# A change to a kernel

A Trainium2 kernel in raw Bass. Each change is traced through the code before it is run; then its result is given, and at the end why.

## The inputs

From the reference program:

~~~python
kernel_name = 'mk_gnn_ffn_d4_gnn_r32_7aec33'
~~~

The reference program's inputs, by name, type and shape:

~~~text
x: float32 [3125, 256]
src: int32 [53125]
dst: int32 [53125]
edge_attr_3: float32 [53125, 3]
edge_weight: float32 [53125]
L0_gnn_W_neigh: float32 [256, 256]
L0_gnn_W_self: float32 [256, 256]
L0_gnn_b_self: float32 [256]
L0_ffn_attention_mask: float32 [8, 1, 1, 128]
L0_ffn_wr: float32 [256, 1]
L0_ffn_br: float32 [1]
L0_ffn_w1: float32 [256, 1024]
L0_ffn_b1: float32 [1024]
L0_ffn_w2: float32 [1024, 256]
L0_ffn_b2: float32 [256]
L1_gnn_W: float32 [256, 256]
L1_gnn_a_src: float32 [8, 32]
L1_gnn_a_dst: float32 [8, 32]
L1_gnn_edge_W: float32 [256, 3]
L1_gnn_edge_b: float32 [256]
L1_gnn_bias: float32 [256]
L1_ffn_gate_w: float32 [256, 8]
L1_ffn_gate_b: float32 [8]
L1_ffn_w1: float32 [8, 256, 1024]
L1_ffn_b1: float32 [8, 1024]
L1_ffn_w2: float32 [8, 1024, 256]
L1_ffn_b2: float32 [8, 256]
L2_gnn_weight_l: float32 [256, 256]
L2_gnn_bias_l: float32 [256]
L2_gnn_weight_r: float32 [256, 256]
L2_gnn_bias_r: float32 [256]
L2_ffn_gamma: float32 [256]
L2_ffn_beta: float32 [256]
L2_ffn_Wr: float32 [256, 8]
L2_ffn_br: float32 [8]
L2_ffn_W1: float32 [8, 256, 512]
L2_ffn_b1: float32 [8, 512]
L2_ffn_W2: float32 [8, 512, 256]
L2_ffn_b2: float32 [8, 256]
L3_gnn_W1: float32 [256, 128]
L3_gnn_b1: float32 [128]
L3_gnn_W2: float32 [128, 256]
L3_gnn_b2: float32 [256]
L3_ffn_W1: float32 [256, 1024]
L3_ffn_b1: float32 [1024]
L3_ffn_Wg: float32 [1024, 8]
L3_ffn_bg: float32 [8]
L3_ffn_Wd: float32 [8, 1024, 256]
L3_ffn_bd: float32 [8, 256]
~~~

## The kernel

This version passes the check below. Parts that the changes do not touch are left out, as marked.

~~~python
import concourse.bass as bass
from concourse import mybir
from concourse.bass import ds
from contextlib import ExitStack
F32, I32, U32 = mybir.dt.float32, mybir.dt.int32, mybir.dt.uint32
ALU, ACT, AX = mybir.AluOpType, mybir.ActivationFunctionType, mybir.AxisListType
P = 128
NODES, D = 3125, 256
EDGES = 53125
NT = 26
ROWS = NT * P
FULL = NODES // P
# ... lines 13 to 20 left out
LANES = 4
BF16 = mybir.dt.bfloat16
ST = 25
SRC = ST * P
BANKS = 7
REGS = 32
CELLS = BANKS * 512
TC = ET // 4
WT = CELLS // P
class Core:
    pass
def tensors(nc, g, stack):
    def sb(name, shape, dt=F32):
        return stack.enter_context(nc.sbuf_tensor(g.tag + name, shape, dt))
# ... lines 35 to 54 left out
    g.counts = nc.dram_tensor("edge_counts", (SRC * CELLS, 1), BF16).ap()
    g.counts_in = [nc.alloc_semaphore(f"counts_in{k}") for k in range(LANES)]
    g.share_cell, g.shares = sb("share_cell", [P, ET], I32), sb("shares", [P, ET])
    g.weights = nc.dram_tensor("edge_weights", (CELLS * SRC, 1), F32).ap()
    g.weights_in = [nc.alloc_semaphore(f"weights_in{k}") for k in range(LANES)]
# ... lines 60 to 62 left out
        sem = lambda n: nc.alloc_semaphore(g.tag + n)
# ... lines 64 to 72 left out
        block = stack.enter_context(nc.Block(g.tag + "load_graph"))
        @block.sync
        def _(sp):
            sp.dma_start(g.dstc[:, :], a.dst_cols).then_inc(idx_loaded, 16)
            sp.dma_start(g.srcc[:, 0:ET], a.src_cols).then_inc(idx_loaded, 16)
            sp.wait_ge(x_cleared, 1)
            for lo, hi, piece in zip(g.x_cuts, g.x_cuts[1:], g.x_in):
                sp.dma_start(g.x[:, lo:hi, :], a.x[lo * P:hi * P, :].rearrange("(t p) d -> p t d", p=P)).then_inc(piece, 16)
            sp.dma_start(g.x[0:REST, FULL, :], a.x[FULL * P:NODES, :]).then_inc(g.x_in[-1], 16)
        @block.gpsimd
        def _(pool):
            nc.gpsimd.memset(g.ident[:, :], 0.0).then_inc(ident0, 1)
            nc.gpsimd.iota(g.iota[:, :], [[1, 2 * P]], base=0, channel_multiplier=0,
                           allow_small_or_imprecise_dtypes=True).then_inc(consts, 1)
            nc.gpsimd.iota(g.node_id[:, :], [[P, NT]], base=0, channel_multiplier=1,
                           allow_small_or_imprecise_dtypes=True).then_inc(consts, 1)
            pool.wait_ge(ident0, 1)
            nc.gpsimd.affine_select(out=g.ident[:, :], in_=g.ident[:, :], compare_op=ALU.not_equal, fill=1.0,
                                    base=0, pattern=[[-1, P]], channel_multiplier=1).then_inc(consts, 1)
# ... lines 92 to 110 left out
        def _(pe):
            pe.wait_ge(win, 2)
            pe.wait_ge(consts, 7)
            nc.tensor.matmul(g.ps[0][:, 0:ET], g.ones[0:1, :], first[0:1, :, :].rearrange("o p k -> o (p k)"), start=True, stop=True).then_inc(win_sum, 1)
def landed(eng, lanes, t):
    eng.wait_ge(lanes[t % LANES], 16 * (t // LANES + 1))
def place_counts(nc, g, pool, lo, hi):
    for t in range(lo, hi):
        if t >= LANES:
            landed(pool, g.counts_in, t - LANES)
        nc.gpsimd.indirect_dma_start(g.counts, bass.IndirectOffsetOnAxis(ap=g.cell[:, t:t + 1].bitcast(U32), axis=0),
                                     g.repeats[:, t:t + 1], None).then_inc(g.counts_in[t % LANES], 16)
def place_weights(nc, g, pool, lo, hi):
    for t in range(lo, hi):
        if t >= LANES:
            landed(pool, g.weights_in, t - LANES)
        nc.gpsimd.indirect_dma_start(g.weights, bass.IndirectOffsetOnAxis(ap=g.share_cell[:, t:t + 1].bitcast(U32), axis=0),
                                     g.shares[:, t:t + 1], None).then_inc(g.weights_in[t % LANES], 16)
# ... lines 129 to 134 left out
        sem = lambda n: nc.alloc_semaphore(g.tag + n)
        stat, aggr, root, inv, shifted, normed, scaled, stored = (sem("ln_" + n) for n in ("stat", "aggr", "root", "inv", "shifted", "normed", "scaled", "stored"))
        shift = stack.enter_context(nc.sbuf_tensor(g.tag + "ln_shift", [P, NT], F32))
        block = stack.enter_context(nc.Block(g.tag + "layer_norm"))
# ... lines 139 to 179 left out
        def _(sp):
            if meanwhile is not None:
                meanwhile(sp)
            by_tile = table.rearrange("(t p) d -> p t d", p=P)
            pieces = ((0, 6), (6, LN_FIRST), (LN_FIRST, 21), (21, NT))
            for lo, hi in pieces:
                sp.wait_ge(scaled, min(hi, BY_ACT))
                if hi > BY_ACT:
                    sp.wait_ge(normed, hi - BY_ACT)
                sp.dma_start(by_tile[:, lo:hi, :], g.xn[:, lo:hi, :]).then_inc(stored, 16)
            sp.wait_ge(stored, 16 * len(pieces))
# ... lines 191 to 206 left out
def turn_sums(nc, g, name, chunks, den_t=None, den=None):
    with ExitStack() as stack:
        turned, back = nc.alloc_semaphore(g.tag + name + "_turned"), [nc.alloc_semaphore(g.tag + name + f"_back{k}") for k in range(2)]
        block = stack.enter_context(nc.Block(g.tag + name + "_turn_sums"))
        W, acc = chunks * P, g.acc[:, :, :].rearrange("p t d -> p (t d)")
        @block.tensor
        def _(pe):
            for t in range(NT):
                if t >= 4:
                    pe.wait_ge(back[t % 2], (t - 4) // 2 + 1)
                for c in range(chunks):
                    last = nc.tensor.transpose(g.ps[t % 4][:, c * P:(c + 1) * P], g.acct[:, c, t * P:(t + 1) * P], g.ident[:, :])
                if den is not None:
                    last = nc.tensor.transpose(g.ps[t % 4][:, W:W + HEADS], den_t[:, t * P:(t + 1) * P], g.ident[0:HEADS, 0:HEADS])
                last.then_inc(turned, 1)
        @block.vector
        def _(dve):
            for t in range(0, NT, 2):
                dve.wait_ge(turned, t + 1)
                last = nc.vector.tensor_copy(acc[:, t * W:(t + 1) * W], g.ps[t % 4][:, 0:W])
                if den is not None:
                    last = nc.vector.tensor_copy(den[:, t, :], g.ps[t % 4][:, W:W + HEADS])
                last.then_inc(back[0], 1)
            dve.wait_ge(back[0], NT // 2)
        @block.scalar
        def _(act):
            for t in range(1, NT, 2):
                act.wait_ge(turned, t + 1)
                last = nc.scalar.activation(acc[:, t * W:(t + 1) * W], g.ps[t % 4][:, 0:W], ACT.Copy)
                if den is not None:
                    last = nc.scalar.activation(den[:, t, :], g.ps[t % 4][:, W:W + HEADS], ACT.Copy)
                last.then_inc(back[1], 1)
            act.wait_ge(back[1], NT // 2)
# ... lines 240 to 242 left out
        sem = lambda n: nc.alloc_semaphore(g.tag + name + n)
        staged = [sem(f"_staged{k}") for k in range(K)]
        turned, lhs_ready, product, used = sem("_turned"), sem("_lhs_ready"), sem("_product"), sem("_used")
        rows = stack.enter_context(nc.sbuf_tensor(g.tag + name + "_rows", [P, 2, K, chunks * P], F32))
        lhs = stack.enter_context(nc.sbuf_tensor(g.tag + name + "_lhs", [P, 2, K * chunks * P], F32))
        block = stack.enter_context(nc.Block(g.tag + name))
# ... lines 249 to 254 left out
        def _(sp):
            if meanwhile is not None:
                meanwhile(sp)
        @block.gpsimd
        def _(pool):
            if any(who == "pool" for who, f in stage):
                with nc.gpsimd.Fori(0, NT // 2) as i:
                    for s in range(2):
                        staging(pool, "pool", 2 * i + s, s)
# ... lines 264 to 296 left out
        def _(act):
            act.sem_inc(lhs_ready, 2)
            with nc.scalar.Fori(0, NT // 2) as i:
                for s in range(2):
                    t = 2 * i + s
                    staging(act, "act", t, s)
                    act.wait_ge(turned, t + 3)
                    act.wait_ge(product, t + 1)
                    nc.scalar.activation(lhs[:, s, :], g.ps[s][:, 0:K * chunks * P], ACT.Copy).then_inc(lhs_ready, 1)
# ... lines 306 to 321 left out
def load_weights(nc, g, name, pairs):
    with ExitStack() as stack:
        loaded = nc.alloc_semaphore(g.tag + name + "_loaded")
        block = stack.enter_context(nc.Block(g.tag + name + "_load"))
        @block.sync
        def _(sp):
            for dst, src in pairs:
                sp.dma_start(dst, src).then_inc(loaded, 16)
            sp.wait_ge(loaded, 16 * len(pairs))
def loads(nc, g, name, pairs):
    loaded = nc.alloc_semaphore(g.tag + name + "_loaded")
# ... lines 333 to 349 left out
        sb = lambda n, s: stack.enter_context(nc.sbuf_tensor(g.tag + n, s, F32))
# ... lines 351 to 358 left out
def layer0_sums(nc, g, a, table, w_self, b_self, inv):
    key_bytes = nc.dram_tensor("key_bytes", (3, ET * P), BF16).ap()
    with ExitStack() as stack:
        sem = lambda n: nc.alloc_semaphore(g.tag + "sum_" + n)
        sb = lambda n, s, d=F32: stack.enter_context(nc.sbuf_tensor(g.tag + "sum_" + n, s, d))
        gathered = [sem(f"gathered{u}") for u in range(U)]
        key_in = [sem(f"key_in{k}") for k in range(2)]
        zeroed, weights_in, shared = sem("weights_zeroed"), sem("weights_in"), sem("shared")
        cleared, negated, far, hot, summed, added, rows_in_, row_key, stored, step, numbered, last_seen, lined, spread, ones_cast = (sem(n) for n in (
            "cleared", "negated", "far", "hot", "tile_summed", "tile_added", "rows_in", "row_key", "stored", "step", "numbered", "last_seen", "lined", "spread", "ones_cast"))
        matched, counted, turned, lifted, product, used, done = (sem(n) for n in (
            "matched", "counted", "turned", "lifted", "product", "used", "done"))
# ... lines 371 to 382 left out
        block = stack.enter_context(nc.Block(g.tag + "sum_edges"))
# ... lines 384 to 386 left out
        def _(sp):
# ... lines 388 to 397 left out
            for c in range(NG0):
# ... lines 399 to 405 left out
                if c == 0:
                    sp.wait_ge(cleared, 2)
                sp.dma_start(*clears[c]).then_inc(zeroed, 16)
            for to, of in clears[NG0:]:
                sp.dma_start(to, of).then_inc(zeroed, 16)
            sp.wait_ge(zeroed, 16 * len(clears))
        @block.gpsimd
        def _(pool):
            nc.gpsimd.iota(own[:, :], [[1, ET]], base=NODES, channel_multiplier=0, allow_small_or_imprecise_dtypes=True).then_inc(numbered, 1)
            for t in range(ET):
                if t >= U:
                    pool.wait_ge(summed, (t - U) // 2 + 1)
                nc.gpsimd.indirect_dma_start(rows[:, t % U, :], None, table,
                                             bass.IndirectOffsetOnAxis(ap=g.srcc[:, t:t + 1].bitcast(U32), axis=0)).then_inc(gathered[t % U], 16)
        @block.tensor
        def _(pe):
# ... lines 422 to 456 left out
            for t in range(ET):
# ... lines 458 to 468 left out
                pe.wait_ge(hot, p + 1)
                if p >= 4:
                    pe.wait_ge(added, p - 3)
# ... lines 472 to 476 left out
                last.then_inc(summed, 1)
            count(NG0 - 1)
        @block.scalar
        def _(act):
            def far_from(p):
                if p >= 2:
                    act.wait_ge(hot, p - 1)
# ... lines 484 to 486 left out
                last.then_inc(far, 1)
            act.wait_ge(negated, 1)
            far_from(0)
            for t in range(ET):
                if t % 2 == 0:
# ... lines 492 to 494 left out
                    if p >= 4:
                        act.wait_ge(summed, p - 3)
                    act.wait_ge(far, p + 1)
                    nc.scalar.activation(onehot[:, p % 4, :], dist[:, p % 2, :], ACT.Relu, bias=g.ones[:, 0:1], scale=-1.0).then_inc(hot, 1)
# ... lines 499 to 503 left out
        def _(dve):
            base = [nc.vector.alloc_register(g.tag + f"sum_base{u}") for u in range(REGS)]
            nc.vector.tensor_scalar(minus_local[:, :], g.local[:, 0:ET], -1.0, None, ALU.mult).then_inc(negated, 1)
# ... lines 507 to 522 left out
            nc.vector.memset(zeros[:, :], 0.0).then_inc(cleared, 1)
            nc.vector.memset(g.acct[:, :, :], 0.0).then_inc(cleared, 1)
# ... lines 525 to 540 left out
            nc.vector.scalar_tensor_tensor(out=low_cell[:, :], in0=srcf[:, :], scalar=float(CELLS), in1=own[:, :], op0=ALU.mult, op1=ALU.add).then_inc(step, 1)
# ... lines 542 to 556 left out
            dve.wait_ge(cleared, 2)
# ... lines 558 to 579 left out
            for t in range(ET):
# ... lines 581 to 595 left out
                dve.wait_ge(summed, p + 1)
                if p:
                    dve.wait_ge(added, p)
                nc.vector.tensor_tensor(g.acct[:, :, ds(b, 2 * P)], g.acct[:, :, ds(b, 2 * P)], sums(p), ALU.add).then_inc(added, 1)
# ... lines 600 to 607 left out
def layer0_neighbours(nc, g, w_neigh, inv):
    with ExitStack() as stack:
        product, added = nc.alloc_semaphore(g.tag + "nb_product"), nc.alloc_semaphore(g.tag + "nb_added")
        block = stack.enter_context(nc.Block(g.tag + "neighbours"))
        @block.tensor
        def _(pe):
            for t in range(NT):
                if t >= 8:
                    pe.wait_ge(added, t - 7)
                for c in range(2):
                    last = nc.tensor.matmul(g.ps[t % 8][:, 0:D], g.acct[:, c, t * P:(t + 1) * P], w_neigh[:, c, :], start=(c == 0), stop=(c == 1))
                last.then_inc(product, 1)
        @block.vector
        def _(dve):
            for t in range(NT):
                dve.wait_ge(product, t + 1)
                nc.vector.scalar_tensor_tensor(out=g.x[:, t, :], in0=g.ps[t % 8][:, 0:D], scalar=inv[:, t:t + 1], in1=g.x[:, t, :],
                                               op0=ALU.mult, op1=ALU.add).then_inc(added, 1)
            dve.wait_ge(added, NT)
class NormTurn:
    def __init__(self, nc, g, name, stack, xnt):
        self.nc, self.g, self.xnt = nc, g, xnt
        self.stat, self.aggr, self.root, self.inv, self.shifted, self.by_act, self.by_dve, self.turned, self.placed = (nc.alloc_semaphore(g.tag + name + n) for n in (
# ... lines 631 to 692 left out
def layer0_ffn(nc, g, a, table):
    scratch = nc.dram_tensor("score_scratch", (ROWS,), F32).ap()
    with ExitStack() as stack:
        sb = lambda n, s: stack.enter_context(nc.sbuf_tensor(g.tag + n, s, F32))
# ... lines 697 to 703 left out
        with ExitStack() as s2:
            sem = lambda n: nc.alloc_semaphore(g.tag + "mod_" + n)
            ranked, selected, hidden, active, summed, used, passed, biased, gated = (sem(n) for n in
                ("ranked", "selected", "hidden", "active", "summed", "used", "passed", "biased", "gated"))
            above, ahead, same = (s2.enter_context(nc.sbuf_tensor(g.tag + n, [P, NT], F32)) for n in ("above", "ahead", "same"))
            junk = s2.enter_context(nc.sbuf_tensor(g.tag + "rank_junk", [P, 3, ROWS], F32))
            before = s2.enter_context(nc.sbuf_tensor(g.tag + "before", [P, P], F32))
# ... lines 711 to 716 left out
            def _(pool):
                nc.gpsimd.affine_select(out=before[:, :], in_=g.ones[:, :], compare_op=ALU.is_gt, fill=0.0, base=0,
                                        pattern=[[-1, P]], channel_multiplier=1).then_inc(passed, 1)
                place_weights(nc, g, pool, 0, PLACED[0])
                for t in range(0, NT):
                    front.normed(pool, t)
                    nc.gpsimd.tensor_tensor(g.x[:, t, :], g.x[:, t, :], g.xn[:, t, :], ALU.add).then_inc(passed, 1)
                place_weights_beside(nc, g, pool, PLACED[0], PLACED[1], hidden, 5, NF * (ROWS // G))
            @block.sync
            def _(sp):
                for dst, src in weights:
                    sp.dma_start(dst, src).then_inc(loaded, 16)
                sp.wait_ge(copied, 1)
                sp.dma_start(scratch.rearrange("(t p) -> t p", p=P), score_rows[:, :]).then_inc(stored, 16)
                sp.wait_ge(stored, 16)
                sp.dma_start(srow[:, :], across(scratch)).then_inc(across_in, 16)
            @block.tensor
            def _(pe):
                pe.sem_inc(hidden, 4)
                for i in range(0, ROWS // G):
# ... lines 737 to 753 left out
                    for s in range(-(-w // P)):
# ... lines 755 to 760 left out
                        last.then_inc(summed, 1)
            @block.scalar
            def _(act):
                front.scalar(act)
                act.sem_inc(active, 4)
                act.sem_inc(summed, 2)
                act.sem_inc(used, 2)
                for i in range(0, ROWS // G):
                    w = min(G, NODES - i * G)
                    for f in range(NF):
                        act.wait_ge(hidden, NF * i + f + 5)
                        if f == 0:
                            act.wait_ge(summed, 2 * i + 2)
                        nc.scalar.activation(ht[:, f, 0:w], g.ps[f % 4][:, 0:w], ACT.Gelu_apprx_tanh,
                                             bias=b1[:, f:f + 1]).then_inc(active, 1)
                    for s in range(-(-w // P)):
                        act.wait_ge(summed, 2 * i + s + 3)
                        nc.scalar.activation(g.acc[:, ds(2 * i + s, 1), :], g.ps[4 + s][:, 0:D], ACT.Copy).then_inc(used, 1)
            @block.vector
            def _(dve):
# ... lines 781 to 826 left out
                def add_bias(t):
                    dve.wait_ge(used, t + 3)
                    nc.vector.tensor_tensor(g.acc[:, t, :], g.acc[:, t, :], b2[:, :], ALU.add).then_inc(biased, 1)
                add_bias(0)
                for t in range(ST):
                    if t + 1 < ST:
                        add_bias(t + 1)
                    dve.wait_ge(biased, t + 1)
# ... lines 835 to 848 left out
        sb = lambda n, s, d=F32: stack.enter_context(nc.sbuf_tensor(g.tag + n, s, d))
# ... lines 850 to 858 left out
        sb = lambda n, s, d=F32: stack.enter_context(nc.sbuf_tensor(g.tag + n, s, d))
# ... lines 860 to 1029 left out
def edge_scores(nc, g, hs, a, attr_parts, w_rows, htable, kept, alpha, dst_chunks, ids):
    with ExitStack() as stack:
        sem = lambda n: nc.alloc_semaphore(g.tag + "s_" + n)
# ... lines 1033 to 1035 left out
        hot, looked, encoded, relued, based, mixed, reduced, totalled, leaked = (sem(n) for n in (
            "hot", "looked_up", "encoded", "relued", "based", "mixed", "reduced", "totalled", "leaked"))
        sb = lambda n, s, d=F32: stack.enter_context(nc.sbuf_tensor(g.tag + "s_" + n, s, d))
# ... lines 1039 to 1044 left out
        block = stack.enter_context(nc.Block(g.tag + "edge_scores"))
        hflat = hs[:, :, :].rearrange("p t d -> p (t d)")
        @block.gpsimd
        def _(pool):
            for t in range(ET):
                if t >= U and t % Q == 0:
                    pool.wait_ge(put[t // Q % PARTS], 16 * (t // U))
                nc.gpsimd.indirect_dma_start(rows[:, t % U, :], None, htable,
                                             bass.IndirectOffsetOnAxis(ap=g.srcc[:, t:t + 1].bitcast(U32), axis=0)).then_inc(gathered[t % U], 16)
# ... lines 1054 to 1079 left out
        def _(pe):
            window = [nc.tensor.alloc_register(g.tag + f"pe_window{u}") for u in range(REGS)]
            for t in range(ET):
# ... lines 1083 to 1091 left out
                pe.wait_ge(hot, t + 1)
# ... lines 1093 to 1099 left out
        def _(act):
            for t in range(ET):
                act.wait_ge(encoded, t + 1)
                if t >= 4:
                    act.wait_ge(mixed, t - 3)
                nc.scalar.activation(enc[:, t % 4, :], g.ps[t % 4][:, 0:D], ACT.Relu).then_inc(relued, 1)
        @block.vector
        def _(dve):
            nc.vector.memset(edge_attr[:, :, :], 1.0).then_inc(ones_set, 1)
            def build(t):
# ... lines 1110 to 1113 left out
                nc.vector.tensor_tensor(onehot_t[:, t % 4, :, :], dst[:, t // Q % PARTS, t % Q * P:(t % Q + 1) * P].unsqueeze(1).to_broadcast([P, 2, P]),
                                        ids[:, t, :].unsqueeze(2).to_broadcast([P, 2, P]), ALU.is_equal).then_inc(hot, 1)
# ... lines 1116 to 1157 left out
def edge_softmax(nc, g, alpha, dst):
    BIG = 1e30
    by_chunk = alpha[:, :, :].rearrange("p (c i) h -> p i c h", c=CH)
    with ExitStack() as stack:
        sem = lambda n: nc.alloc_semaphore(g.tag + "m_" + n)
        sb = lambda n, s, d=F32: stack.enter_context(nc.sbuf_tensor(g.tag + n, s, d))
        turned, placed, step, diff, ends, wide, expd, shared, back, home, breaks, barred, scanned, opened = (sem(n) for n in (
            "turned", "placed", "step", "diff", "ends", "wide", "exp", "shared", "back", "home", "breaks", "barred", "scanned", "opened"))
        ordered = ordered_scores(g)
        score, fwd, bwd = sb("score_t", [P, CE]), sb("fwd", [P, CE]), sb("bwd", [P, CE])
        fresh, fresh_b = g.acct[:, 0, :], g.acct[:, 1, :]
        edge, row = sb("chunk_edge", [P, 4]), sb("chunk_edge_row", [1, 4 * P])
# ... lines 1170 to 1181 stand in the diff
        def _(pe):
            for k, (q, m) in enumerate(groups):
                if k >= 4:
                    pe.wait_ge(placed, k - 3)
                for i in range(m):
                    last = nc.tensor.transpose(g.ps[k % 4][:, i * P:(i + 1) * P], ordered[:, q + i, :], g.ident[:, :])
                last.then_inc(turned, 1)
            pe.wait_ge(ends, 1)
            for r in range(4):
                last = nc.tensor.transpose(g.ps[4][0:1, r * P:(r + 1) * P], edge[:, r:r + 1], g.ident[:, :])
# ... lines 1192 to 1285 left out
            nc.vector.tensor_scalar(fwd[:, :], cur, edge[:, 3:4], carry[:, 0:1], ALU.is_equal, ALU.mult)
            done(nc.vector.tensor_scalar(fresh[:, :], cur, edge[:, 2:3], carry[:, 1:2], ALU.is_equal, ALU.mult))
            done(nc.vector.scalar_tensor_tensor(out=bwd[:, :], in0=bwd[:, :], scalar=1e-10, in1=fwd[:, :], op0=ALU.max, op1=ALU.add))
            done(nc.vector.tensor_tensor(bwd[:, :], bwd[:, :], fresh[:, :], ALU.add))
            for k, (q, m) in enumerate(groups):
                cols = slice(q * P, (q + m) * P)
                done(nc.vector.reciprocal(bwd[:, cols], bwd[:, cols]))
                nc.vector.tensor_tensor(score[:, cols], score[:, cols], bwd[:, cols], ALU.mult).then_inc(shared, 1)
RG = 6
def weighted_sum(nc, g, kept, weight, bias):
    with ExitStack() as stack:
# ... lines 1297 to 1309 stand in the diff
            for k in range(ET // Q):
# ... lines 1311 to 1325 stand in the diff
        @block.tensor
        def _(pe):
            for p in range(PAIRS):
                pe.wait_ge(hot, p + 1)
                if p >= 4:
                    pe.wait_ge(added, p - 3)
                pe.wait_ge(weighed, p + 1)
                for c in range(2):
                    nc.tensor.matmul(sums(p)[:, c, :], part[:, p % 4, 1, c * P:(c + 1) * P], onehot[:, p % 4, P:3 * P], start=True, stop=False)
                    last = nc.tensor.matmul(sums(p)[:, c, 0:P], part[:, p % 4, 0, c * P:(c + 1) * P], onehot[:, p % 4, 0:P], start=False, stop=True)
                last.then_inc(summed, 1)
            pe.wait_ge(added, PAIRS)
            for t in range(ST):
                if t >= 4:
                    pe.wait_ge(raised, t - 3)
# ... lines 1341 to 1344 left out
        def _(act):
            def far_from(p):
                if p >= 2:
                    act.wait_ge(hot, p - 1)
# ... lines 1349 to 1351 left out
                last.then_inc(far, 1)
            act.wait_ge(negated, 1)
            far_from(0)
            for p in range(PAIRS):
                if p + 1 < PAIRS:
                    far_from(p + 1)
                if p >= 4:
                    act.wait_ge(summed, p - 3)
                act.wait_ge(far, p + 1)
                nc.scalar.activation(onehot[:, p % 4, :], dist[:, p % 2, :], ACT.Relu, bias=g.ones[:, 0:1], scale=-1.0).then_inc(hot, 1)
        @block.vector
        def _(dve):
            base = [nc.vector.alloc_register(g.tag + f"base{u}") for u in range(REGS)]
            nc.vector.tensor_scalar(minus_local[:, :], g.local[:, 0:ET], -1.0, None, ALU.mult).then_inc(negated, 1)
            nc.vector.memset(g.acct[:, :, :], 0.0).then_inc(cleared, 1)
            dve.wait_ge(cleared, 1)
            LAG = 2
            def weigh(p):
                t = 2 * p
                if p >= 4:
                    dve.wait_ge(summed, p - 3)
                if t % Q == 0:
                    dve.wait_ge(loaded[t // Q % RG], 16 * (t // Q // RG + 1))
                nc.vector.tensor_tensor(part[:, p % 4, :, :].rearrange("p k (h d) -> p (k h) d", d=HD),
                                        rows[:, t // Q % RG, t % Q:t % Q + 2, :].rearrange("p k (h d) -> p (k h) d", d=HD),
                                        weight[:, t:t + 2, :].rearrange("p k h -> p (k h)").unsqueeze(2).to_broadcast([P, 2 * HEADS, HD]), ALU.mult).then_inc(weighed, 1)
            for p in range(LAG):
                weigh(p)
            for p in range(PAIRS):
# ... lines 1381 to 1386 left out
                dve.wait_ge(summed, p + 1)
                if p:
                    dve.wait_ge(added, p)
                nc.vector.tensor_tensor(g.acct[:, :, ds(b, 2 * P)], g.acct[:, :, ds(b, 2 * P)], sums(p), ALU.add).then_inc(added, 1)
            dve.wait_ge(biased, ST)
            for t in range(ST):
                dve.wait_ge(turned, t + 1)
                nc.vector.tensor_tensor(g.x[:, t, :], g.x[:, t, :], g.ps[4 + t % 4][:, 0:D], ALU.add).then_inc(raised, 1)
            dve.wait_ge(raised, ST)
# ... lines 1396 to 1398 left out
def route(nc, g, name, logits, picks, capacity, slots, r, src, table, place=None):
    with ExitStack() as stack:
        sem = lambda n: nc.alloc_semaphore(g.tag + name + n)
        sb = lambda n, s, d=F32: stack.enter_context(nc.sbuf_tensor(g.tag + name + n, s, d))
        step, masks, counted, shifted, expd, table_stored, sorted_hot, scaled_hot, inverted, idled = (sem(n) for n in (
            "_step", "_masks", "_counted", "_shifted", "_exp", "_table_stored", "_sorted_hot", "_scaled_hot", "_inverted", "_idled"))
        T, S = r.tiles, 5 if r.weighs else 2
# ... lines 1406 to 1420 left out
        block = stack.enter_context(nc.Block(g.tag + name))
# ... lines 1422 to 1424 left out
        def _(sp):
            if table is None:
                return
            sp.dma_start(table.rearrange("(t p) d -> p t d", p=P), src[:, :, :]).then_inc(table_stored, 16)
            sp.wait_ge(table_stored, 16)
# ... lines 1430 to 1443 left out
        def _(pe):
            pe.wait_ge(counted, 1)
            nc.tensor.matmul(g.ps[0][:, 0:NT * E], upto[:, :], every[:, :, :].rearrange("p t e -> p (t e)"), start=True, stop=True)
            nc.tensor.matmul(g.ps[1][:, 0:NT * E], g.ones[:, :], every[:, :, :].rearrange("p t e -> p (t e)"), start=True, stop=True).then_inc(counted, 1)
            for k in range(picks):
                pe.wait_ge(sorted_hot, (S + 1) * (k + 1))
                pe.wait_ge(scaled_hot, k + 1)
                for t in range(NT):
                    last = nc.tensor.matmul(g.ps[2][:, 0:S * T], hot_place[k][:, t, :], sets[k][:, t, :],
                                            start=(k == 0 and t == 0), stop=(k == picks - 1 and t == NT - 1))
            last.then_inc(inverted, 1)
        @block.scalar
        def _(act):
            act.wait_ge(shifted, 1)
            if picks == 1:
                nc.scalar.activation(expt[:, :, :], tmp[:, :, :], ACT.Exp).then_inc(expd, 1)
            else:
                nc.scalar.activation(z[:, :], z[:, :], ACT.Exp).then_inc(expd, 1)
            for k in range(picks):
                act.wait_ge(sorted_hot, (S + 1) * k + 1)
                nc.scalar.activation(sets[k][:, :, T:2 * T], hot_tile[k][:, :, :], ACT.Copy, scale=g.node_id[:, 0:1]).then_inc(scaled_hot, 1)
        @block.vector
        def _(dve):
# ... lines 1467 to 1521 left out
            for k in range(picks):
# ... lines 1523 to 1542 left out
                hot = [P, NT, T]
                nc.vector.tensor_tensor(hot_tile[k][:, :, :], g.iota[:, 0:T].unsqueeze(1).to_broadcast(hot),
                                        tile_f[:, :].unsqueeze(2).to_broadcast(hot), ALU.is_equal).then_inc(sorted_hot, 1)
# ... lines 1546 to 1549 left out
                nc.vector.tensor_tensor(sets[k][:, :, 0:T], hot_tile[k][:, :, :],
                                        g.iota[:, k * NT + 1:(k + 1) * NT + 1].unsqueeze(2).to_broadcast(hot), ALU.mult).then_inc(sorted_hot, 1)
                if r.weighs:
# ... lines 1553 to 1556 left out
                    for j in range(3):
                        nc.vector.tensor_tensor(sets[k][:, :, (2 + j) * T:(3 + j) * T], hot_tile[k][:, :, :],
                                                parts[:, j, :].unsqueeze(2).to_broadcast(hot), ALU.mult).then_inc(sorted_hot, 1)
# ... lines 1560 to 1574 left out
def new_route(nc, g, stack, name, picks, rows, weighs=False):
    r = Route()
    sb = lambda n, s, d=F32: stack.enter_context(nc.sbuf_tensor(g.tag + name + n, s, d))
# ... lines 1578 to 1580 left out
    r.back = nc.dram_tensor(g.tag + name + "_back", (picks * ROWS + rows, D), F32).ap()
# ... lines 1582 to 1591 left out
def collect_rows(nc, g, name, r, picks, held, out=None):
    G = 4
    with ExitStack() as stack:
        sem = lambda n: nc.alloc_semaphore(g.tag + name + n)
        chunks = [(lo, min(lo + G, NT)) for lo in range(0, NT, G)]
        back_in, added, out_stored = [sem(f"_back_in{c}") for c in range(len(chunks))], sem("_added"), sem("_out_stored")
        block = stack.enter_context(nc.Block(g.tag + name + "_collect"))
        @block.sync
        def _(sp):
# ... lines 1601 to 1605 left out
            for lo, hi in chunks:
                sp.wait_ge(added, min(hi, ST))
# ... lines 1608 to 1613 left out
        def _(dve):
            n = 0
            for c, (lo, hi) in enumerate(chunks):
                dve.wait_ge(back_in[c], 16 * picks)
                if r.weighs:
                    nc.vector.tensor_tensor(g.x[:, lo:hi, :], g.x[:, lo:hi, :], held[0][:, lo:hi, :], ALU.add).then_inc(added, 1)
                    n += 1
                    continue
                for k in range(picks):
                    if k:
                        dve.wait_ge(added, n)
                    for t in range(lo, hi):
                        nc.vector.scalar_tensor_tensor(out=g.x[:, t, :], in0=held[k][:, t, :], scalar=r.weight[:, k, t:t + 1],
                                                       in1=g.x[:, t, :], op0=ALU.mult, op1=ALU.add).then_inc(added, 1)
                        n += 1
            dve.wait_ge(added, n)
def norm_gate(nc, g, name, wg, pairs, bias, logits, out, zeros, clears, g_cols=None, b_cols=None, start=None, place=None):
# ... lines 1631 to 1633 left out
    with ExitStack() as stack:
        sem = lambda n: nc.alloc_semaphore(g.tag + name + n)
        loaded, zero, cleared = sem("_loaded"), sem("_zero"), sem("_cleared")
        stat, aggr, root, inv, shifted, normed, scaled, widened = (sem(n) for n in (
            "_stat", "_aggr", "_root", "_inv", "_shifted", "_normed", "_scaled", "_widened"))
        turned, placed, product, lined, back, folded, summed = (sem(n) for n in (
            "_turned", "_placed", "_product", "_lined", "_back", "_folded", "_summed"))
        sb = lambda n, sh: stack.enter_context(nc.sbuf_tensor(g.tag + name + n, sh, F32))
# ... lines 1642 to 1644 left out
        block = stack.enter_context(nc.Block(g.tag + name))
        w = wide[:, 0, :, :] if twice else wg
        @block.sync
        def _(sp):
            for dst, src in pairs:
                sp.dma_start(dst, src).then_inc(loaded, 16)
            sp.wait_ge(zero, 1)
            for to, of in clears:
                sp.dma_start(to, of).then_inc(cleared, 16)
            if start is not None:
                start(sp)
            sp.wait_ge(loaded, 16 * len(pairs))
            sp.wait_ge(cleared, 16 * len(clears))
        @block.gpsimd
        def _(pool):
            nc.gpsimd.memset(zeros, 0.0).then_inc(zero, 1)
            if twice:
                pool.wait_ge(loaded, 16 * len(pairs))
                for c in range(2):
                    nc.gpsimd.tensor_scalar(wide[:, 0, c, :], wg[:, c, :], g_cols[:, c:c + 1], None, ALU.mult).then_inc(folded, 1)
                    nc.gpsimd.tensor_scalar(wide[:, 1, c, :], wg[:, c, :], b_cols[:, c:c + 1], None, ALU.mult).then_inc(folded, 1)
            if place is not None:
                place(pool)
        @block.tensor
        def _(pe):
# ... lines 1670 to 1695 left out
            for q in range(NQ + 2):
# ... lines 1697 to 1702 left out
                if q == 2:
# ... lines 1704 to 1709 left out
                    last.then_inc(summed, 1)
# ... lines 1711 to 1743 left out
        def _(dve):
# ... lines 1745 to 1770 left out
            dve.wait_ge(summed, 1)
# ... lines 1772 to 1787 left out
def layer1_ffn(nc, g, a, table):
    with ExitStack() as stack:
        sb = lambda n, s, d=F32: stack.enter_context(nc.sbuf_tensor(g.tag + n, s, d))
# ... lines 1791 to 1798 left out
        with ExitStack() as s2:
# ... lines 1800 to 1804 left out
            turned, xt_ready, hidden, active, product, copied, weighed, masked, guarded, capped, unfilled = (
                sem(n) for n in ("turned", "xt_ready", "hidden", "active", "product", "copied", "weighed", "masked", "guarded", "capped", "unfilled"))
# ... lines 1807 to 1886 left out
            def _(dve):
# ... lines 1888 to 1897 left out
                for e in range(E):
# ... lines 1899 to 1901 left out
                    for n in range(NR):
# ... lines 1903 to 1906 left out
                        nc.vector.tensor_scalar(v, v, r.slot_weight[:, e * NR + n:e * NR + n + 1], None, ALU.mult).then_inc(weighed, 1)
                        dve.wait_ge(weighed, NR * e + n + 1)
# ... lines 1909 to 1939 left out
def layer2_ffn(nc, g, a, table):
    with ExitStack() as stack:
        sb = lambda n, s, d=F32: stack.enter_context(nc.sbuf_tensor(g.tag + n, s, d))
# ... lines 1943 to 1963 left out
        with ExitStack() as s2:
# ... lines 1965 to 1968 left out
            turned, xt_ready, hidden, biased, active, turned_h, ht_ready, product, copied = (sem(n) for n in (
                "turned", "xt_ready", "hidden", "biased", "active", "turned_h", "ht_ready", "product", "copied"))
# ... lines 1971 to 1988 left out
            def _(pe):
# ... lines 1990 to 2001 left out
                def first_layer(i):
                    nc.tensor.reg_load(own, r.expert[0:1, ds(2 * i, 2)])
                    for s in range(2):
# ... lines 2005 to 2007 left out
                        pe.wait_ge(biased, t + 1)
# ... lines 2009 to 2043 left out
            def _(act):
                act.sem_inc(xt_ready, 2)
                for i in range(0, PAIRS):
# ... lines 2047 to 2054 left out
                    for s in range(2):
                        t = 2 * i + s
                        act.wait_ge(biased, t + 3)
                        nc.scalar.activation(h[:, s, :], h[:, s, :], ACT.Gelu).then_inc(active, 1)
            @block.vector
            def _(dve):
                own = [nc.vector.alloc_register(g.tag + f"dve_owner{s}") for s in range(2)]
                own2 = [nc.vector.alloc_register(g.tag + f"dve_owner_out{s}") for s in range(2)]
                dve.sem_inc(biased, 2)
                dve.sem_inc(ht_ready, 2)
                def add_bias(i):
                    nc.vector.reg_load(own, r.expert[0:1, ds(2 * i, 2)])
                    for s in range(2):
# ... lines 2068 to 2071 left out
                        nc.vector.tensor_tensor(h[:, s, :], g.ps[2 + s][:, :], b1[:, ds(e * H2, H2)], ALU.add).then_inc(biased, 1)
# ... lines 2073 to 2099 left out
def layer3_ffn(nc, g, a, table):
# ... lines 2101 to 2103 left out
    with ExitStack() as stack:
        sb = lambda n, s, d=F32: stack.enter_context(nc.sbuf_tensor(g.tag + n, s, d))
        r = new_route(nc, g, stack, "top", 1, T3 * P)
        w1, b1, wd, bd = sb("w1", [P, 2, H3]), sb("b1", [P, NF]), sb("wd", [P, NF, E * D]), g.acc[:, :, :].rearrange("p t d -> p (t d)")[:, 0:E * D]
        with ExitStack() as s1:
# ... lines 2109 to 2111 left out
            with ExitStack() as s2:
# ... lines 2113 to 2119 left out
                hidden, active, product, lifted, summed, used, loaded, no_nodes, blank_cols, cols_ready, fold_ready = (sem(n) for n in (
                    "hidden", "active", "product", "lifted", "summed", "used", "loaded", "no_nodes", "blank_cols", "cols_ready", "fold_ready"))
# ... lines 2122 to 2131 left out
                blank, pads_cleared = sem("blank"), sem("pads_cleared")
                zeros = s2.enter_context(nc.sbuf_tensor(g.tag + "zero_row", [P, D], F32))
                @block.gpsimd
                def _(pool):
                    nc.gpsimd.memset(zeros[:, :], 0.0).then_inc(blank, 1)
                @block.sync
                def _(sp):
                    for dst, src in weights:
                        sp.dma_start(dst, src).then_inc(loaded, 16)
                    sp.wait_ge(blank, 1)
# ... lines 2142 to 2157 left out
                def _(pe):
# ... lines 2159 to 2178 left out
                    def fold_quarters(i):
# ... lines 2180 to 2186 left out
                        last.then_inc(summed, 1)
# ... lines 2188 to 2229 left out
                def _(act):
                    front.scalar(act)
                    act.sem_inc(active, 4)
                    for i in range(NI):
                        w = width(i)
                        if i >= 2:
                            act.wait_ge(product, i - 1)
                            act.wait_ge(rows_turned, 4 * (i - 1))
                        for f in range(NF):
                            act.wait_ge(hidden, NF * i + f + 5)
                            nc.scalar.activation(ht[:, i % 2, f, 0:w], g.ps[f % 4][:, 0:w], ACT.Gelu, bias=b1[:, f:f + 1]).then_inc(active, 1)
                @block.vector
                def _(dve):
# ... lines 2243 to 2259 left out
                    for i in range(NI):
# ... lines 2261 to 2264 left out
                        if i >= 1:
                            dve.wait_ge(summed, i)
# ... lines 2267 to 2269 left out
                        dve.wait_ge(summed, i + 1)
# ... lines 2271 to 2322 left out
            def _(act):
                for t in range(T3):
                    if t >= 4:
                        act.wait_ge(product, t // 2 * 2 - 2)
                    act.wait_ge(turned[0], t + 1)
                    to, of = lift(t, 0)
                    nc.scalar.activation(to, of, ACT.Copy).then_inc(lifted[0], 1)
# ... lines 2330 to 2370 left out
class StepNorm:
    def __init__(self, nc, g, name, stack, cuts):
        self.nc, self.g, self.cuts = nc, g, cuts
        self.stat, self.aggr, self.root, self.inv, self.shifted, self.by_act, self.by_dve = (nc.alloc_semaphore(g.tag + name + n) for n in (
# ... lines 2375 to 2406 left out
def weighted_products(nc, g, a, table, bias, pairs):
# ... lines 2408 to 2410 left out
    with ExitStack() as stack:
        sem = lambda n: nc.alloc_semaphore(g.tag + "b_" + n)
        sb = lambda n, s, d=F32: stack.enter_context(nc.sbuf_tensor(g.tag + "b_" + n, s, d))
        loaded = [sem(f"loaded{k}") for k in range(S)]
        stored, listed, fetched, used, done, lifted, numbered, biased, held = (sem(n) for n in (
            "rows_stored", "listed", "fetched", "used", "done", "lifted", "numbered", "biased", "held"))
        norm = StepNorm(nc, g, "l2_norm", stack, (0, 4, LN_FIRST, NT))
        weights, extra, idx = sb("weights", [P, S, half]), sb("extra", [P, WT - whole, D]), sb("idx", [P, WT - whole, 2], I32)
        block = stack.enter_context(nc.Block(g.tag + "weighted_products"))
# ... lines 2420 to 2424 left out
        def _(sp):
# ... lines 2426 to 2428 left out
            for lane in g.weights_in:
                sp.wait_ge(lane, 16 * (ET // LANES))
# ... lines 2431 to 2448 left out
        def _(pool):
            nc.gpsimd.memset(idx[:, :, :], 0).then_inc(numbered, 1)
            pool.wait_ge(numbered, 1)
            nc.gpsimd.iota(idx[0:rest, 0, :], [[0, 2]], base=whole * P, channel_multiplier=1).then_inc(numbered, 1)
            pool.wait_ge(stored, 16)
            pool.wait_ge(listed, 16 * (WT - whole))
            for k in range(WT - whole):
                nc.gpsimd.indirect_dma_start(extra[:, k, :], None, table,
                                             bass.IndirectOffsetOnAxis(ap=idx[:, k, 0:1].bitcast(U32), axis=0)).then_inc(fetched, 16)
            place_counts(nc, g, pool, COUNTED[0], COUNTED[1])
# ... lines 2459 to 2476 left out
        def _(act):
            norm.scalar(act)
            for h in range(2):
                for b in range(8):
                    if b < 7:
                        act.wait_ge(done, 7 * h + b + 1)
                    else:
                        act.wait_ge(used, WT * (h + 1))
                    at = h * half + b % 4 * w
                    nc.scalar.activation(g.acct[:, b // 4, at:at + w], g.ps[b][:, 0:w], ACT.Copy).then_inc(lifted, 1)
        @block.vector
        def _(dve):
            norm.vector(dve)
            norm.normed(dve, norm.BY_ACT - 1)
            norm.normed(dve, NT - 1)
            dve.wait_ge(held, 16 * len(pairs))
            nc.vector.tensor_tensor(bias[:, 0, :], bias[:, 0, :], bias[:, 1, :], ALU.add).then_inc(biased, 1)
            dve.wait_ge(biased, 1)
            nc.vector.tensor_tensor(g.x[:, 0:ST, :], g.x[:, 0:ST, :], bias[:, 0, :].unsqueeze(1).to_broadcast([P, ST, D]), ALU.add).then_inc(biased, 1)
            dve.wait_ge(biased, 2)
def layer2_sums(nc, g, wl, wr):
    with ExitStack() as stack:
        turned, placed, product, added, stat, aggr = (nc.alloc_semaphore(g.tag + "o_" + n) for n in ("turned", "placed", "product", "added", "stat", "aggr"))
        xnt = stack.enter_context(nc.sbuf_tensor(g.tag + "o_xnt", [P, 4, 2, P], F32))
        block = stack.enter_context(nc.Block(g.tag + "layer2_sums"))
        AHEAD = 3
        @block.gpsimd
        def _(pool):
            place_counts(nc, g, pool, COUNTED[1], COUNTED[2])
        @block.tensor
        def _(pe):
# ... lines 2508 to 2515 left out
            for t in range(ST):
                if t + AHEAD < ST:
                    turn(t + AHEAD)
                if t >= 4:
                    pe.wait_ge(added, t - 3)
# ... lines 2521 to 2528 left out
        def _(act):
            for t in range(ST):
                act.wait_ge(turned, t + 1)
                if t >= 4:
                    act.wait_ge(product, t - 3)
                nc.scalar.activation(xnt[:, t % 4, :, :], g.ps[t % 4][:, 0:D].rearrange("p (c n) -> p c n", c=2), ACT.Copy).then_inc(placed, 1)
        @block.vector
        def _(dve):
            def statistics(t):
                dve.wait_ge(added, t + 1)
# ... lines 2539 to 2542 left out
            for t in range(ST):
                dve.wait_ge(product, t + 1)
                nc.vector.tensor_tensor(g.x[:, t, :], g.x[:, t, :], g.ps[4 + t % 4][:, 0:D], ALU.add).then_inc(added, 1)
# ... lines 2546 to 2555 left out
        sb = lambda n, s: stack.enter_context(nc.sbuf_tensor(g.tag + n, s, F32))
# ... lines 2557 to 2570 left out
class Front:
    def __init__(self, nc, g, a, stack, k):
        sem = lambda n: nc.alloc_semaphore(g.tag + "front_" + n)
        sb = lambda n, s, d=F32: stack.enter_context(nc.sbuf_tensor(g.tag + "front_" + n, s, d))
        self.nc, self.g, self.a, self.k = nc, g, a, k
        (self.loaded, self.stat, self.aggr, self.root, self.inv, self.averaged, self.centred, self.scaled, self.turned, self.lhs_ready, self.product,
         self.evicted, self.high, self.middle, self.rested, self.low, self.listed, self.rooted, self.degrees, self.own_ready, self.owned, self.offset, self.biased) = (sem(n) for n in (
            "loaded", "stat", "aggr", "root", "inv", "averaged", "centred", "scaled", "turned", "lhs_ready", "product",
            "evicted", "high", "middle", "rested", "low", "listed", "rooted", "degrees", "own_ready", "owned", "offset", "biased"))
# ... lines 2580 to 2588 left out
    def gpsimd(self, pool):
# ... lines 2590 to 2594 left out
        for t in range(ST):
            nc.gpsimd.tensor_tensor(g.x[:, t, :], g.x[:, t, :], k.b2[:, :], ALU.add).then_inc(self.biased, 1)
        pool.wait_ge(self.biased, ST)
# ... lines 2598 to 2717 left out
class Middle:
    def __init__(self, nc, g, stack, k):
        sem = lambda n: nc.alloc_semaphore(g.tag + "mid_" + n)
        self.nc, self.g, self.k = nc, g, k
        self.turned, self.added, self.scaled, self.shifted, self.relued, self.high, self.rested, self.middle, self.low = (sem(n) for n in (
            "turned", "added", "scaled", "shifted", "relued", "high", "rested", "middle", "low"))
# ... lines 2724 to 2730 left out
    def tensor(self, pe):
# ... lines 2732 to 2736 left out
        pe.wait_ge(self.added, BANKS)
# ... lines 2738 to 2757 left out
    def vector(self, dve):
        nc, g, hs, parts = self.nc, self.g, self.k.hs, self.k.parts
        for b in range(BANKS):
            lo, hi = self.span(b)
            dve.wait_ge(self.turned, b + 1)
            nc.vector.tensor_tensor(hs[:, lo:hi], hs[:, lo:hi], g.ps[b][:, 0:hi - lo], ALU.add).then_inc(self.added, 1)
        def shift(b):
            lo, hi = self.span(b)
            n, v = (hi - lo) // C3, hs[:, lo:hi].rearrange("p (t d) -> p t d", d=C3)
            dve.wait_ge(self.added, b + 1)
# ... lines 2768 to 2782 left out
def count_products(nc, g, name, lead, parts, owners, out, own=None):
    S = 5
    with ExitStack() as stack:
        sem = lambda n: nc.alloc_semaphore(g.tag + name + n)
        sb = lambda n, s, d=F32: stack.enter_context(nc.sbuf_tensor(g.tag + name + n, s, d))
        loaded = [sem(f"_loaded{k}") for k in range(S)]
        used, lifted, turned, cut, left, done, out_ready = (sem(n) for n in (
            "_used", "_lifted", "_turned", "_cut", "_left", "_done", "_out_ready"))
        counts, extra = sb("_counts", [P, S, CELLS], BF16), sb("_extra", [P, ET])
        extra_parts, extra_rest = sb("_extra_parts", [TC, 3, 4 * C3], BF16), g.xn[0:TC, 0:2, :].rearrange("p t d -> p (t d)")
        lead = lead(stack)
        block = stack.enter_context(nc.Block(g.tag + name))
# ... lines 2795 to 2798 left out
        def _(sp):
            lead.sync(sp)
            for lane in g.counts_in:
                sp.wait_ge(lane, 16 * (ET // LANES))
            for s in range(ST):
                if s >= S:
                    sp.wait_ge(used, s - S + 1)
                sp.dma_start(counts[:, s % S, :], g.counts[s * P * CELLS:(s + 1) * P * CELLS, :].rearrange("(p n) o -> p (n o)", p=P)).then_inc(loaded[s % S], 16)
        @block.tensor
        def _(pe):
            lead.tensor(pe)
            for s in range(ST):
# ... lines 2811 to 2817 left out
                for k in range(3):
                    for b in range(BANKS):
                        last = nc.tensor.matmul(g.ps[b][:, 0:cells(b)], parts[:, k, s * P:(s + 1) * P], counts[:, s % S, b * 512:b * 512 + cells(b)],
# ... lines 2821 to 2854 left out
        def _(pool):
            lead.gpsimd(pool)
# ... lines 2857 to 2869 left out
def layer3_gnn(nc, g, a, table):
    with ExitStack() as stack:
        sb = lambda n, s, d=F32: stack.enter_context(nc.sbuf_tensor(g.tag + n, s, d))
# ... lines 2873 to 2882 left out
        with ExitStack() as s2:
            product, placed = nc.alloc_semaphore(g.tag + "end_product"), nc.alloc_semaphore(g.tag + "end_placed")
            block = s2.enter_context(nc.Block(g.tag + "gcn_end"))
            @block.tensor
            def _(pe):
                for t in range(ST):
                    if t >= 8:
                        pe.wait_ge(placed, t - 7)
                    nc.tensor.matmul(g.ps[t % 8][:, 0:D], out[:, t * P:(t + 1) * P], w2[:, :], start=True, stop=True).then_inc(product, 1)
            @block.vector
            def _(dve):
                for t in range(ST):
                    dve.wait_ge(product, t + 1)
                    nc.vector.scalar_tensor_tensor(out=g.x[:, t, :], in0=g.ps[t % 8][:, 0:D], scalar=dinv[:, t:t + 1], in1=g.x[:, t, :],
                                                   op0=ALU.mult, op1=ALU.add).then_inc(placed, 1)
                dve.wait_ge(placed, ST)
# ... lines 2899 to 2961 left out
~~~

## The check

Each version is built for the chip and then run in the instruction-level simulator with its race detector on. The run must end, and the outputs must be finite and agree with the reference within bounds. A version can fail by a data race, a semaphore race, a deadlock, NaN or inf, wrong values, a read of memory that it has not written, or a refusal by the build. The simulator fills memory that was never written with NaN and refuses most reads of bytes that still belong to an earlier tile.

## Change 1, to the kernel above

~~~diff
--- before.py
+++ after.py
@@ -1170,12 +1170,24 @@
         dist, same, before = sb("dist", [P, P], I32), sb("same_head", [P, P], I32), sb("chunk_mask", [P, 2, P])
         cand, cand2, carry, same_f, dist_f = sb("cand", [P, 2, P]), sb("cand2", [P, 2, P]), sb("carry", [P, 2]), sb("same_f", [P, P]), sb("dist_f", [P, P])
         goes_on = sb("goes_on", [P, 2, P])
+        blank, zeroed = sem("blank"), [sem(f"counts_zeroed{k}") for k in range(LANES)]
+        no_edges = sb("no_edges", [P, CELLS], BF16)
         block = stack.enter_context(nc.Block(g.tag + "edge_softmax"))
         groups = [(q, min(4, CT - q)) for q in range(0, CT, 4)]
         HALF = 4
         CUT = 4 * HALF * P
+        @block.sync
+        def _(sp):
+            sp.wait_ge(blank, 1)
+            for c in range(ST):
+                if c >= LANES:
+                    landed(sp, zeroed, c - LANES)
+                sp.dma_start(g.counts[c * P * CELLS:(c + 1) * P * CELLS, :].rearrange("(p n) o -> p (n o)", p=P), no_edges[:, :]).then_inc(zeroed[c % LANES], 16)
+            for c in range(ST - LANES, ST):
+                landed(sp, zeroed, c)
         @block.gpsimd
         def _(pool):
+            nc.gpsimd.memset(no_edges[:, :], 0.0).then_inc(blank, 1)
             nc.gpsimd.iota(dist[:, :], [[-1, P]], base=0, channel_multiplier=1).then_inc(diff, 1)
             place_weights(nc, g, pool, PLACED[2], PLACED[3])
         @block.tensor
@@ -1297,13 +1309,12 @@
         sem = lambda n: nc.alloc_semaphore(g.tag + "w_" + n)
         sb = lambda n, s, d=F32: stack.enter_context(nc.sbuf_tensor(g.tag + "w_" + n, s, d))
         loaded = [sem(f"loaded{k}") for k in range(RG)]
-        weighed, summed, added, cleared, negated, far, hot, blank, zeroed, biased, turned, raised = (sem(n) for n in (
-            "weighed", "summed", "added", "cleared", "negated", "far", "hot", "blank", "counts_zeroed", "biased", "turned", "raised"))
+        weighed, summed, added, cleared, negated, far, hot, biased, turned, raised = (sem(n) for n in (
+            "weighed", "summed", "added", "cleared", "negated", "far", "hot", "biased", "turned", "raised"))
         rows, part = sb("rows", [P, RG, Q, D]), sb("part", [P, 4, 2, D])
         onehot, dist, minus_local = sb("onehot", [P, 4, 3 * P]), sb("dist", [P, 2, 3 * P]), sb("minus_local", [P, ET])
         PAIRS = ET // 2
         sums = lambda p: g.ps[p % 4][:, :].rearrange("p (c n) -> p c n", c=2)
-        no_edges = sb("no_edges", [P, CELLS], BF16)
         block = stack.enter_context(nc.Block(g.tag + "weighted_sum"))
         @block.sync
         def _(sp):
@@ -1311,15 +1322,8 @@
                 if k >= RG:
                     sp.wait_ge(weighed, Q // 2 * (k - RG + 1))
                 sp.dma_start(rows[:, k % RG, :, :], kept[k]).then_inc(loaded[k % RG], 16)
-                if k % 4 == 3 and k // 4 < ST:
-                    if k == 3:
-                        sp.wait_ge(blank, 1)
-                    c = k // 4
-                    sp.dma_start(g.counts[c * P * CELLS:(c + 1) * P * CELLS, :].rearrange("(p n) o -> p (n o)", p=P), no_edges[:, :]).then_inc(zeroed, 16)
-            sp.wait_ge(zeroed, 16 * ST)
         @block.gpsimd
         def _(pool):
-            nc.gpsimd.memset(no_edges[:, :], 0.0).then_inc(blank, 1)
             for t in range(ST):
                 nc.gpsimd.tensor_tensor(g.x[:, t, :], g.x[:, t, :], bias[:, :], ALU.add).then_inc(biased, 1)
             place_weights_beside(nc, g, pool, PLACED[3], PLACED[4], summed, 1, PAIRS)
~~~

### Trace

**Step 1. The diff, in order.**
- edge_softmax, allocations: new semaphores `blank` and `zeroed[0..3]`, and a new SBUF tile `no_edges` [128, 3584] BF16.
- edge_softmax, `@block.sync`: new body with 25 DMAs from `no_edges` into `g.counts`, on four lane semaphores.
- edge_softmax, `@block.gpsimd`: a memset of `no_edges` placed before the iota of `dist`.
- weighted_sum, allocations: `blank`, `zeroed` and `no_edges` go.
- weighted_sum, sync: the interleaved clears, `sp.wait_ge(blank, 1)` and the final wait `16 * ST` go.
- weighted_sum, gpsimd: the memset goes.

**Step 2. Names and shapes.** `LANES = 4` and `landed` stand at module level. `sem` and `sb` are defined in edge_softmax before the added lines. The semaphore names become `m_blank` and `m_counts_zeroed0..3`, which do not repeat any of the listed `m_` names. CELLS = 7 * 512 = 3584 and SRC = 25 * 128 = 3200. Piece c covers rows c * 458752 to (c+1) * 458752, viewed as [128, 3584], matching `no_edges`. The last piece, c = 24, ends at 25 * 458752 = 11468800 = SRC * CELLS, exactly the end of `g.counts`. Both sides are BF16, so the sync queue is asked for no cast.

**Step 3. Can a clear read `no_edges` before it is zero?** The writer is `nc.gpsimd.memset(no_edges[:, :], 0.0).then_inc(blank, 1)`. The reader stands behind `sp.wait_ge(blank, 1)`. The increment is attached to the memset, and the Trainium skill's GPSIMD page states that completion means the writes have drained into SBUF on all eight cores. All 3584 columns are covered. That wait closes it, and later pieces only read.

**Step 4. The lanes by hand.** For c = 0..3 there is no wait, and each lane has one DMA in flight. At c = 4, `landed(sp, zeroed, 0)` waits lane 0 for 16 before lane 0's second DMA. At c = 12, it waits for c = 8: lane 0 at 16 * (8 // 4 + 1) = 48, after pieces 0, 4 and 8. At c = 24, it waits for c = 20: lane 0 at 96, after its six pieces 0 to 20.

The tail waits for c = 21, 22 and 23 on lanes 1, 2 and 3 at 96, six pieces each, and for c = 24 on lane 0 at 112, seven pieces. Could two DMAs on one lane satisfy a wait between them, the hazard the Trainium skill's DMA page gives for shared semaphores? No lane issues its next DMA before the previous full 16, so each value has one meaning. Every target is reachable.

**Step 5. Can the pool body stall sync?** The memset is the pool's first instruction and waits for nothing. The lane waits inside `place_weights(nc, g, pool, PLACED[2], PLACED[3])` come after it. Sync waits only on `blank` and its own DMAs, and the new increments feed no other printed engine body. No cycle arises.

**Step 6. Neighbours of the memset.** The next pool instruction, `iota(dist...)`, writes a different tile and still increments `diff` by one, so counts on `diff` are unchanged. Nothing between them needs a same-engine order.

**Step 7. Who else touches `g.counts` then?** The pool's DMAs in edge_softmax go to `g.weights`, a separate DRAM tensor. The printed `place_counts` calls are in weighted_products and layer2_sums, after layer 1's attention; the reader is count_products. Could an earlier scatter or clear now overlap? Any scatter before weighted_sum would have been erased by the old clears there, so useful data cannot depend on that order. The printed edge_softmax bodies have no other access to `g.counts`. The clears finish before the block ends because sync waits for the last piece of all four lanes, and each earlier piece was awaited on its lane.

**Step 8. Is there already a sync body in edge_softmax?** Lines 1192 to 1285 are not printed in full. The printed edge_softmax declares pool, then tensor; elsewhere the sync body is printed before pool. Nothing printed shows a duplicate.

**Step 9. Life of the tile.** `no_edges` leaves the stack with edge_softmax. The tail `landed` loop guarantees that all source reads are done. Its bytes may have belonged to a tile of edge_scores, whose block ended earlier. Still-running weight scatters read `g.share_cell` and `g.shares`, tiles held for the whole graph.

**Step 10. Space.** `no_edges` takes 7168 bytes per partition. The one-row reduction `fresh = g.acct[:, 0, :]` suggests CE = 3328, making `score`, `fwd` and `bwd` 39936 bytes. The other printed tiles are `edge` 16, `row` 2048, `dist` and `same` 1024, `before` 1024, `cand` and `cand2` 2048, `carry` 8, `same_f` and `dist_f` 1024, and `goes_on` 1024: 8216 bytes. With `no_edges` the scope is 55320 bytes.

For scale, old weighted_sum with Q = 4 held rows 24576, part 8192, onehot 6144, dist 3072, minus_local 1664 and no_edges 7168: 50816 bytes. The new scope is about 4.4 KiB larger than one known to fit. The four large tiles `x`, `xn`, `acc` and `acct` at 26624 each come to 106496; with an `alpha` of about 13 KiB and small per-edge tables the sum stays plausibly under 208 KiB. The full total cannot be formed, so this risk stays open but small.

**Step 11. weighted_sum after the removal.** The lost waits are `blank` (guarding only the clears) and the final `zeroed` wait. Row loads keep `sp.wait_ge(weighed, Q // 2 * (k - RG + 1))`, and each load is awaited by DVE through `loaded[t // Q % RG]`. The pool now begins with the bias additions, whose increments still reach ST. No printed line there uses `no_edges`, `blank` or `zeroed`; the tuple has ten targets and ten names.

**Step 12. Semaphore budget.** Five are added and two removed, net three more. The Trainium skill gives 256 per core; whether names are recycled between phases is not printed, so this remains a minor uncertainty.

**Step 13. Weighing.** No race, wrong count or lost ordering follows from the printed lines. The riskiest new access is the sync DMA reading `no_edges`, closed by `sp.wait_ge(blank, 1)`, with its end closed by the four tail `landed` waits. The leftover doubt is a build refusal over SBUF space or semaphores. The forecast is a pass.

Verdict before the run: it passes the check (chance of passing: 86 in 100).

### Result

The version passed the check. It also gave the right result on a Trainium2 chip.

## Why change 1 passed

A near version failed with a semaphore race:

~~~text
SemaphoreRace: SP (I-28971) waits for semaphore $194 layer1_gnn_m_counts_zeroed >= 16, which can be met by SP (I-28966) (incremented it to 16) and also by SP (I-28969) (incremented it to 64): on hardware the wait may pass after either.
~~~

From that version to this one:

~~~diff
--- before.py
+++ after.py
@@ -1171,5 +1171,5 @@
         cand, cand2, carry, same_f, dist_f = sb("cand", [P, 2, P]), sb("cand2", [P, 2, P]), sb("carry", [P, 2]), sb("same_f", [P, P]), sb("dist_f", [P, P])
         goes_on = sb("goes_on", [P, 2, P])
-        blank, zeroed = sem("blank"), sem("counts_zeroed")
+        blank, zeroed = sem("blank"), [sem(f"counts_zeroed{k}") for k in range(LANES)]
         no_edges = sb("no_edges", [P, CELLS], BF16)
         block = stack.enter_context(nc.Block(g.tag + "edge_softmax"))
@@ -1181,8 +1181,9 @@
             sp.wait_ge(blank, 1)
             for c in range(ST):
-                if c >= 4:
-                    sp.wait_ge(zeroed, 16 * (c - 3))
-                sp.dma_start(g.counts[c * P * CELLS:(c + 1) * P * CELLS, :].rearrange("(p n) o -> p (n o)", p=P), no_edges[:, :]).then_inc(zeroed, 16)
-            sp.wait_ge(zeroed, 16 * ST)
+                if c >= LANES:
+                    landed(sp, zeroed, c - LANES)
+                sp.dma_start(g.counts[c * P * CELLS:(c + 1) * P * CELLS, :].rearrange("(p n) o -> p (n o)", p=P), no_edges[:, :]).then_inc(zeroed[c % LANES], 16)
+            for c in range(ST - LANES, ST):
+                landed(sp, zeroed, c)
         @block.gpsimd
         def _(pool):
~~~

The place most easily broken is the throttle on the added clears: up to four DMAs from `no_edges` are in flight while SP waits for an older one. `then_inc(zeroed[c % LANES], 16)` gives each of the four its own semaphore, and `landed(sp, zeroed, c - LANES)` holds a lane until its previous DMA has counted its full 16. At c = 4 only piece 0 has used lane 0, so 16 has one meaning. The tail loop waits for 96 on lanes 1 to 3 and 112 on lane 0.

The near version used one `zeroed` and `sp.wait_ge(zeroed, 16 * (c - 3))`. At c = 4 it waits for 16 with four DMAs outstanding. The message says the wait can be met by I-28966 (to 16) and by I-28969 (to 64), likely pieces 0 and 3.

The rule comes from the message; the DMA page supports it: DMAs in flight on one semaphore can fill each other's count, so each slot that is waited for alone, while others whose increments are not ordered after its increment are in flight, needs its own semaphore. The older clears in weighted_sum also shared one `zeroed`, but their only wait on it was for the total, `16 * ST`, which needs every DMA. The memset is ordered by `sp.wait_ge(blank, 1)`. This version gave the right result on a chip; the near version's chip behaviour is not run.

The trace in hindsight. The forecast was right. Step 4 decided it, asking about shared semaphores and answering with the lane counts, which recount correctly: 16 at c = 4, 48 at c = 12, 96 at c = 24, then 96, 96, 96 and 112. Step 8 is false in "elsewhere the sync body is printed before pool": layer0_ffn and layer3_ffn print pool first. Steps 7, 8, 10 and 12 leaned on left-out lines; step 10 also assumed Q = 4 and an `alpha` size. Its sums, 8216, 55320 and 50816, hold. The result settles the doubts over space and semaphore count, and over a duplicate sync body.

To carry over. When DMA clears move into a loop that throttles itself on completions, check that each intermediate wait counts every DMA issued so far on its semaphore, unless the increment of each uncounted one is ordered after those it counts; DMAs in flight together may share one semaphore when the wait is for the total of all DMAs issued on it so far.
